# A change to a kernel

A Trainium2 kernel in raw Bass. Each change is traced through the code before it is run; then its result is given, and at the end why.

## The inputs

From the reference program:

~~~python
kernel_name = 'mk_gnn_resnorm_d2_gnn_r32_b1bfe8'
~~~

The reference program's inputs, by name, type and shape:

~~~text
x: float32 [3125, 16]
src: int32 [100000]
dst: int32 [100000]
edge_attr_16: float32 [100000, 16]
L0_gnn_W_msg: float32 [16, 256]
L0_gnn_b_msg: float32 [256]
L0_gnn_W_attn: float32 [16, 256]
L0_gnn_b_attn: float32 [256]
L1_gnn_eps1: float32 []
L1_gnn_w1a: float32 [16, 16]
L1_gnn_b1a: float32 [16]
L1_gnn_w1b: float32 [16, 16]
L1_gnn_b1b: float32 [16]
L1_gnn_eps2: float32 []
L1_gnn_w2a: float32 [16, 16]
L1_gnn_b2a: float32 [16]
L1_gnn_w2b: float32 [16, 16]
L1_gnn_b2b: float32 [16]
~~~

## The kernel

This version passes the check below. Parts that the changes do not touch are left out, as marked.

~~~python
from contextlib import ExitStack
import concourse.bass as bass
from concourse import mybir
F32 = mybir.dt.float32
BF16 = mybir.dt.bfloat16
FP16 = mybir.dt.float16
I32 = mybir.dt.int32
ALU = mybir.AluOpType
ACT = mybir.ActivationFunctionType
AX = mybir.AxisListType
P = 128
N = 3125
E = 100000
F = 16
C = F * F
NT = -(-N // P)
NP = NT * P
G = 8
GROUPS = (E + N * (G - 1)) // G
T = -(-GROUPS // (3 * P)) * 3
S = T * P
ROW = 102
KROWS = 100
SR = 256
SROWS = -(-E // SR)
STEPS = -(-(T + NT) // 4) * 4
WIN = 20
NW = NP // WIN
WG = 8
CW = WIN * NT
EU = 3
UNITS = -(-E // (EU * P))
ET = UNITS * EU
LOOPS = ((E // G) // (3 * P) + 1, T // 3)
JOINS = ((E // G // P + NT + 3) // 4, STEPS // 4)
CH = 3 * P
BIG = 1.0e30
FAR = 3.0e38
FLAG = N
PREP = 8
PP = 125
PC = E // PP // PREP
EPS = 1e-5
EXACT = 256
BLOCKS = [(n0, min(512, NP - n0)) for n0 in range(0, NP, 512)]
NB = len(BLOCKS)
assert GROUPS <= S and PP * PC * PREP == E and NW % WG == 0 and NW * WIN == NP
def ge(eng, sema, value):
    if not isinstance(value, int) or value > 0:
        eng.wait_ge(sema, value)
def program(nc, x, src, dst, ef, w_msg, b_msg, w_att, b_att, gin, out):
    with ExitStack() as ctx:
        def sem(name):
            return ctx.enter_context(nc.semaphore(name))
        def sb(name, shape, dt, at=ctx):
            return at.enter_context(nc.sbuf_tensor(name, shape, dt))
        def dram(name, shape, dt):
            return nc.dram_tensor(name, shape, dt).ap()
# ... lines 59 to 66 left out
        fence_d = dram("fence_d", (S + 1,), BF16)
        left_d = dram("left_d", (NW, P, CW), BF16)
        extra_d = dram("extra_d", (3 * F, NP), F32)
        group_sums = dram("group_sums", (T, P, 3 * C), F32)
        bank = [ctx.enter_context(nc.psum_tensor(f"bank{i}", [P, 512], F32)) for i in range(8)]
# ... lines 72 to 74 left out
        iotaf = sb("iotaf", [P, P], F32)
        iota_key = sb("iota_key", [P, CW], FP16)
        iota_lo = sb("iota_lo", [P, P], FP16)
        ones_row = sb("ones_row", [1, P], F32)
        w500 = sb("w500", [P, NW], F32)
        wst = sb("wst", [KROWS, 2 * C], BF16)
        own_t = sb("own_t", [P, T], F32)
# ... lines 82 to 84 left out
        step_w128 = sb("step_w128", [P, STEPS], F32)
        win_unit = sb("win_unit", [1, NW + 1], I32)
        kb = sb("kb", [P, ET], F32)
        lo = sb("lo", [P, ET], BF16)
# ... lines 89 to 108 left out
        rl_i = sb("rl_i", [1, SROWS], I32, search)
        rl_f = sb("rl_f", [1, max(SROWS, 3 * (NW + 1) + 2)], F32, search)
        rl_b = sb("rl_b", [P, SROWS], F32, search)
        less = sb("less", [P, NT, SROWS], BF16, search)
# ... lines 113 to 169 left out
        st2 = sb("st2", [P, NT], F32, level2)
        level2.close()
        levels.close()
        levelx = ExitStack()
        x_sb = sb("x_sb", [P, NT, F], F32, levelx)
        sum0 = sb("sum0", [P, NT, F], F32, levelx)
        square0 = sb("square0", [P, NT, F], F32, levelx)
        levelx.close()
        ginx = ExitStack()
        cnt = sb("cnt", [P, NT, NP], BF16, ginx)
        hot_lo = sb("hot_lo", [P, EU, P], BF16, ginx)
        hot_sq = sb("hot_sq", [P, EU - 1, P], BF16, ginx)
        minus_lo = sb("minus_lo", [P, ET], F32, ginx)
        hot_key = sb("hot_key", [P, EU, CW], BF16, ginx)
        one_col = sb("one_col", [P, 1], F32, ginx)
        zero_b = sb("zero_b", [P, CW], BF16, ginx)
        xs = sb("xs", [P, NT, 3, F], BF16, ginx)
        xr = sb("xr", [P, NT, F], F32, ginx)
        xt = sb("xt", [F, 2, 512], F32, ginx)
        agg = sb("agg", [3 * F, 2, 512], F32, ginx)
        ut = sb("ut", [F, 2, 512], F32, ginx)
        gw = sb("gw", [3 * F, 2, F], F32, ginx)
        gwe = sb("gwe", [F, 2, F], F32, ginx)
        gb = sb("gb", [F, 2, F], F32, ginx)
        gba = sb("gba", [F, 2], F32, ginx)
        gbb = sb("gbb", [1, 2, F], F32, ginx)
        geps = sb("geps", [F, 2], F32, ginx)
        left = sb("left", [P, CW], BF16, ginx)
        left_any = sb("left_any", [P, CW], BF16, ginx)
        left_p = sb("left_p", [P, 1], F32, ginx)
        left_1 = sb("left_1", [1, 1], F32, ginx)
        flag = sb("flag", [1, 1], I32, ginx)
        left_sums = sb("left_sums", [3 * F, WIN], F32, ginx)
        extra = sb("extra", [3 * F, 512], F32, ginx)
        hn = sb("hn", [P, NT, F], F32, ginx)
        hn2 = sb("hn2", [P, NT, F], F32, ginx)
        ginx.close()
        (const_ready, pool_step, dve_step, in_x, in_last, in_src, pad_out, last_ready, last_bcast, rows_found, search_in,
         start_ready, start_turned, start_kept, start_out, row_in, row_ready, row_out, nm_in, nm_turned, scatter_ready,
         scattered, table_in, carry_ready, carry_turned, carry_scanned, carry_back, owner_ready, owner_out, owner_in,
         fence_ready, fence_out, owners_turned, tables_ready, w_in, w_split, w_out, wk_ready, wk_bcast, er_in, er_ready,
         er_turned, fill_ready, rows_high, rows_resid, rows_mid, rows_done, x_out, pre_fill, flag_done, tr_done, eft_done,
         mm_done, p1, p2, p3, exp_done, p5, sum_done, mtr_done, mev_done, sev_done, fence_in, scan_done, back_done, scans_ready, mc_done,
         mtb_done, sub_done, wexp_done, wmul_done, own_done, node_ps, node_add, ln_var, ln_sd, x1_ready, hot_ready,
         hot_used, win_ps, win_ev, gin_in, xs_ready, conv_ps, conv_ev, xt_ps, xt_ev, hid_ps, hid_ev, map2, lsm_e, lsm_s,
         lsm_l, y_ready, out_done, zero_ready, x_zero, lo_ready, sq_done, left_ready, left_or, left_out, left_past, any_ready, any_turned, flag_ready, zeros_out,
         left_in, left_ps, left_kept, sums_out, extra_in, agg_ready) = [sem(n) for n in (
             "const_ready pool_step dve_step in_x in_last in_src pad_out last_ready last_bcast rows_found search_in "
             "start_ready start_turned start_kept start_out row_in row_ready row_out nm_in nm_turned scatter_ready "
             "scattered table_in carry_ready carry_turned carry_scanned carry_back owner_ready owner_out owner_in "
             "fence_ready fence_out owners_turned tables_ready w_in w_split w_out wk_ready wk_bcast er_in er_ready "
             "er_turned fill_ready rows_high rows_resid rows_mid rows_done x_out pre_fill flag_done tr_done eft_done "
             "mm_done p1 p2 p3 exp_done p5 sum_done mtr_done mev_done sev_done fence_in scan_done back_done scans_ready mc_done "
             "mtb_done sub_done wexp_done wmul_done own_done node_ps node_add ln_var ln_sd x1_ready hot_ready "
             "hot_used win_ps win_ev gin_in xs_ready conv_ps conv_ev xt_ps xt_ev hid_ps hid_ev map2 lsm_e lsm_s "
             "lsm_l y_ready out_done zero_ready x_zero lo_ready sq_done left_ready left_or left_out left_past any_ready any_turned flag_ready zeros_out left_in left_ps left_kept sums_out extra_in agg_ready").split()]
        ef_ld = [sem(f"ef_ld{i}") for i in range(2)]
        rows_out = [sem(f"rows_out{i}") for i in range(2)]
        blk_in = [sem(f"blk_in{i}") for i in range(3)]
        h_in = [sem(f"h_in{i}") for i in range(3)]
        spill_out = [sem(f"spill_out{i}") for i in range(3)]
        md_in = [sem(f"md_in{i}") for i in range(4)]
        def loops(eng):
            return eng.value_load(counts[0:1, 0:1], min_val=LOOPS[0] - 3, max_val=LOOPS[1] - 3) + 3
        def joins(eng):
            return eng.value_load(counts[0:1, 1:2], min_val=JOINS[0] - 3, max_val=JOINS[1] - 3) + 3
        def dense_windows(eng):
            return eng.value_load(counts[0:1, 2:3], min_val=0, max_val=NW - 1) + 1
        def window_units(engine, v):
            return nc.values_load_multi_w_load_instructions(win_unit[0:1, bass.ds(WG * v, WG + 1)], [engine], min_val=0,
                                                            max_val=UNITS - 1)[1]
        block = ctx.enter_context(nc.Block())
        @block.sync
        def _(sp):
            sp.wait_ge(const_ready, 4)
            with nc.allow_non_contiguous_dma(reason="the last destination of each search row"):
                sp.dma_start(rl_i[0:1, 0:SROWS - 1],
                             dst[0:(SROWS - 1) * SR].rearrange("(a r c) -> a r c", a=1, c=SR)[:, :, SR - 1]).then_inc(in_last, 16)
            last = E - (SROWS - 1) * SR
            sp.dma_start(dst_rows[0:SROWS - 1, :], dst[0:(SROWS - 1) * SR].rearrange("(r c) -> r c", c=SR)).then_inc(pad_out, 16)
            sp.dma_start(dst_rows[SROWS - 1:SROWS, 0:last], dst[(SROWS - 1) * SR:E].rearrange("(a c) -> a c", a=1)).then_inc(pad_out, 16)
            sp.dma_start(dst_rows[SROWS - 1:SROWS, last:SR], pads_i[0:1, 0:SR - last]).then_inc(pad_out, 16)
            sp.dma_start(x_table[0:N, :], x).then_inc(x_out, 16)
            sp.dma_start(x_table[FLAG:FLAG + N, :].rearrange("(p r) f -> p (r f)", p=PP), ones_t[:, :]).then_inc(x_out, 16)
            sp.dma_start(group_table.rearrange("(t p) k -> t (p k)", p=P), pads[0:T, 0:4 * P]).then_inc(x_out, 16)
            sp.dma_start(edge_rows[E:E + G, :].rearrange("(a e) r -> a (e r)", a=1),
                         pads[0:1, 0:G * ROW // 2].bitcast(BF16)).then_inc(x_out, 16)
            sp.wait_ge(start_kept, 1)
            sp.dma_start(start_row_d[0:NP].rearrange("(t p) -> t p", p=P), start_t[:, :]).then_inc(start_out, 16)
            sp.dma_start(start_row_d[NP:NP + 8].rearrange("(a p) -> a p", a=1), pad_end[0:1, :]).then_inc(start_out, 16)
            sp.wait_ge(start_out, 32)
            sp.dma_start(r_a[0:1, :], start_row_d.rearrange("(a p) -> a p", a=1)).then_inc(row_in, 16)
            sp.dma_start(r_b[0:1, :], start_row_d[1:NP + 1].rearrange("(a p) -> a p", a=1)).then_inc(row_in, 16)
            sp.wait_ge(row_ready, 1)
            sp.dma_start(g0_row_d.rearrange("(a p) -> a p", a=1), r_g[0:1, :]).then_inc(row_out, 16)
            sp.dma_start(slot_row_d.rearrange("(a p) -> a p", a=1), r_c[0:1, :]).then_inc(row_out, 16)
            sp.wait_ge(row_out, 32)
            sp.dma_start(nm4[:, 0, :], g0_row_d.rearrange("(t p) -> t p", p=P)).then_inc(nm_in, 16)
            sp.dma_start(nm4[:, 1, :], slot_row_d.rearrange("(t p) -> t p", p=P)).then_inc(nm_in, 16)
            sp.dma_start(nm4[:, 2, :], start_row_d[1:NP + 1].rearrange("(t p) -> t p", p=P)).then_inc(nm_in, 16)
            sp.dma_start(nm4[:, 3, :], start_row_d[0:NP].rearrange("(t p) -> t p", p=P)).then_inc(nm_in, 16)
# ... lines 271 to 280 left out
            def spill(t, b):
                sp.wait_ge(sev_done, t + 1)
                sp.dma_start(group_sums[bass.ds(t, 1)].rearrange("a p c -> p (a c)"), spb[:, b, :]).then_inc(spill_out[b], 16)
            for t in range(3):
                spill(t, t)
            n3 = loops(sp)
            with sp.Fori(1, n3) as i:
                for b in range(3):
                    spill(3 * i + b, b)
# ... lines 290 to 294 left out
            def load(k, b):
                ge(sp, node_ps, k - 3)
                sp.nop(nofuse=True)
                tile = sp.value_load(step_tile[0:1, bass.ds(k, 1)], min_val=0, max_val=T - 1)
                sp.dma_start(md[:, b, :], group_sums[bass.ds(tile, 1)].rearrange("a p c -> p (a c)")).then_inc(md_in[b], 16)
            for k in range(4):
                load(k, k)
            with sp.Fori(1, joins(sp)) as i:
                for b in range(4):
                    load(4 * i + b, b)
            sp.wait_ge(x_zero, 1)
            sp.dma_start(x_sb[:, 0:NT - 1, :], x[0:(NT - 1) * P, :].rearrange("(t p) f -> p t f", p=P)).then_inc(in_x, 16)
            sp.dma_start(x_sb[0:N - (NT - 1) * P, NT - 1, :], x[(NT - 1) * P:N, :]).then_inc(in_x, 16)
            sp.wait_ge(x1_ready, 1)
            for c in range(2):
# ... lines 310 to 313 left out
                sp.dma_start(gb[:, c, :], wb).then_inc(gin_in, 16)
                with nc.allow_non_contiguous_dma(reason="a bias of 16, one on each partition"):
                    sp.dma_start(gba[:, c:c + 1], ba.rearrange("(f a) -> f a", a=1)).then_inc(gin_in, 16)
                sp.dma_start(gbb[0:1, c, :], bb.rearrange("(a f) -> a f", a=1)).then_inc(gin_in, 16)
                sp.dma_start(geps[:, c:c + 1], eps.rearrange("(a f) -> a f", a=1).to_broadcast([F, 1])).then_inc(gin_in, 16)
            hw = dense_windows(sp)
            with sp.Fori(0, hw) as w:
                sp.wait_ge(left_ready, w + 1)
                sp.nop(nofuse=True)
                sp.dma_start(left_d[bass.ds(w, 1)].rearrange("a p c -> p (a c)"), left[:, :]).then_inc(left_out, 16)
            sp.wait_ge(flag_ready, 1)
            some = sp.value_load(flag[0:1, 0:1], min_val=0, max_val=1)
            with sp.If(some == 1):
                sp.wait_ge(left_out, 16 * hw + 16)
                sp.nop(nofuse=True)
                for k in range(NP // 200):
                    sp.dma_start(extra_d[:, k * 200:(k + 1) * 200], zero_b[0:3 * F, 0:400].bitcast(F32)).then_inc(zeros_out, 16)
                sp.wait_ge(zeros_out, 16 * (NP // 200))
                for c in range(2):
                    with sp.Fori(0, hw) as w:
                        sp.dma_start(left[:, :], left_d[bass.ds(w, 1)].rearrange("a p c -> p (a c)")).then_inc(left_in, 16)
                        sp.wait_ge(left_kept, hw * c + w + 1)
                        sp.nop(nofuse=True)
                        sp.dma_start(extra_d[:, bass.ds(w * WIN, WIN)], left_sums[:, :]).then_inc(sums_out, 16)
                        sp.wait_ge(sums_out, (hw * c + w) * 16 + 16)
                        sp.nop(nofuse=True)
                    for q, (n0, n) in enumerate(BLOCKS):
                        ge(sp, agg_ready, c * NB + q)
                        sp.dma_start(extra[:, 0:n], extra_d[:, n0:n0 + n]).then_inc(extra_in, 16)
            sp.wait_ge(y_ready, 1)
            sp.dma_start(out[0:(NT - 1) * P, :].rearrange("(t p) f -> p t f", p=P), hn[:, 0:NT - 1, :]).then_inc(out_done, 16)
            sp.dma_start(out[(NT - 1) * P:N, :], hn[0:N - (NT - 1) * P, NT - 1, :]).then_inc(out_done, 16)
            sp.wait_ge(out_done, 32)
        @block.gpsimd
        def _(pool):
            done = [0]
            def link(ins):
                done[0] += 1
                ins.then_inc(pool_step, 1)
                pool.wait_ge(pool_step, done[0])
            def iota(t, pattern, channel=0):
                link(pool.iota(t, pattern, base=0, channel_multiplier=channel, allow_small_or_imprecise_dtypes=True))
# ... lines 356 to 361 left out
            iota(iotaf[:, :], [[1, P]])
            iota(iota_key[:, :], [[1, CW]])
            iota(iota_lo[:, :], [[1, P]])
            iota(node_id[:, :], [[P, NT]], 1)
            iota(w500[:, :], [[CW, NW]])
            for m in (identf, identb):
                link(pool.memset(m[:, :], 0.0))
                link(pool.affine_select(out=m[:, :], in_=m[:, :], compare_op=ALU.not_equal, fill=1.0, base=0,
                                        pattern=[[-1, P]], channel_multiplier=1))
            pool.sem_inc(const_ready, 4)
            pool.memset(rows[:, :, :, 96:99], 1.0).then_inc(pre_fill, 1)
            pool.memset(rows[:, :, :, 99:100], 0.0).then_inc(pre_fill, 1)
# ... lines 374 to 387 left out
            link(pool.memset(er[:, 1, :, :], -4 * NP))
            pool.sem_inc(fill_ready, 3)
            pool.wait_ge(scatter_ready, 1)
            pool.wait_ge(x_out, 64)
            for t in range(NT):
                pool.indirect_dma_start(group_table, bass.IndirectOffsetOnAxis(ap=slot_i[:, t:t + 1], axis=0),
                                        pay[:, t, :], None, bounds_check=S - 1, oob_is_err=False).then_inc(scattered, 16)
            pool.wait_ge(tables_ready, 1)
            base = done[0]
            def fetch(t, b):
                ge(pool, tr_done, t - 2)
                pool.nop(nofuse=True)
                pool.tensor_copy(estc[:, b:b + 1], est_i[:, bass.ds(t, 1)]).then_inc(pool_step, 1)
                pool.wait_ge(pool_step, base + 1 if isinstance(t, int) and t == 0 else base + 2 * t)
                pool.nop(nofuse=True)
                pool.indirect_dma_start(blk[:, b, :, :].rearrange("p g r -> p (g r)"), None, edge_rows,
                                        bass.IndirectOffsetOnAxis(ap=estc[:, b:b + 1], axis=0)).then_inc(blk_in[b], 16)
            def gather(t, b, i):
                pool.wait_ge(blk_in[b], 16 * (i + 1))
                ge(pool, h_in[b], 16 * G * i)
                ge(pool, p1, G * (t - 2))
                pool.nop(nofuse=True)
                srcs = blk[:, b, :, :].rearrange("p g r -> p (g r)").bitcast(I32)\
                    .rearrange("p (g r) -> p g r", g=G)[:, :, KROWS // 2]
                pool.tensor_tensor(idxi[:, b, :], srcs, empty[:, bass.ds(t * G, G)], ALU.add).then_inc(pool_step, 1)
                pool.wait_ge(pool_step, base + 2 * t + 3)
                pool.nop(nofuse=True)
                for j in range(G):
                    pool.indirect_dma_start(hb[:, b, j, :], None, x_table,
# ... lines 417 to 420 left out
            for t in range(3):
                fetch(t + 1, (t + 1) % 3)
                gather(t, t, 0)
            with pool.Fori(1, n3) as i:
                for b in range(3):
                    fetch(3 * i + b + 1, (b + 1) % 3)
# ... lines 427 to 429 left out
            pool.nop(nofuse=True)
            pool.memset(x_sb[:, :, :], 0.0).then_inc(x_zero, 1)
        @block.tensor
        def _(pe):
# ... lines 434 to 460 left out
            def turn(t, b):
                pe.wait_ge(flag_done, t + 1)
                ge(pe, eft_done, t)
                for j in range(G):
                    mm = pe.transpose(turned[0:KROWS, j * P:(j + 1) * P], blk[:, b, j, 0:KROWS], identb[:, :])
                mm.then_inc(tr_done, 1)
            def message(t, b, j):
                if j == 0:
                    pe.wait_ge(eft_done, t + 1)
                ge(pe, p1, G * t + j - 3)
                pe.matmul(bank[j % 4][:, :], eft[:, b, j, :], wst[:, :], start=True, stop=True).then_inc(mm_done, 1)
            def total(t, b, j):
                if j == 0:
                    ge(pe, sev_done, t)
                if j % 4 == 0:
                    pe.wait_ge(p5, 2 * t + j // 4 + 1)
                mm = pe.matmul(bank[5][:, :], identf[:, :], em[:, b, j, :, :].rearrange("p a c -> p (a c)"),
                               start=(j == 0), stop=(j == G - 1))
                if j == G - 1:
                    mm.then_inc(sum_done, 1)
            def turn_max(t, b):
                pe.wait_ge(p2, 4 * t + 4)
                ge(pe, mev_done, t)
                for h in range(2):
                    mm = pe.transpose(bank[6][:, h * P:(h + 1) * P], spb[:, b, h * P:(h + 1) * P], identf[:, :])
                mm.then_inc(mtr_done, 1)
            def step(t, b, before=3, left=3):
                def totals(*slots):
                    for j in slots:
                        if before >= 2:
                            total(t - 2, (b + 1) % 3, j)
# ... lines 492 to 525 left out
            def turn_back(k, b):
                pe.wait_ge(mc_done, k + 1)
                ge(pe, sub_done, k - 3)
                for h in range(2):
                    mm = pe.transpose(bank[b][:, h * P:(h + 1) * P], mc[:, b, h, :], identf[:, :])
                mm.then_inc(mtb_done, 1)
            def to_nodes(k, b):
                pe.wait_ge(wmul_done, k + 1)
                ge(pe, node_add, k - 3)
                pe.matmul(bank[4 + b][:, :], own_hot[:, b, :], md[:, b, C:3 * C], start=True, stop=True).then_inc(node_ps, 1)
            def join(k, b, more=True):
                if more:
                    turn_back(k + 2, (b + 2) % 4)
                to_nodes(k, b)
# ... lines 540 to 546 left out
            for b in range(4):
                join(4 * n4 - 4 + b, b, b < 2)
            pe.wait_ge(zero_ready, 1)
            def windows(v):
                units = window_units(mybir.EngineType.PE, v)
                for b in range(WG):
                    w = WG * v + b
                    ge(pe, win_ev, w - 3)
                    ge(pe, left_past, w - 3)
                    pe.nop(nofuse=True)
                    pe.matmul(bank[b % 4][:, 0:CW], zero_b[:, 0:P], zero_b[:, :], start=True, stop=False)
                    with pe.Fori(units[b], units[b + 1] + 1) as i:
                        for q in range(EU):
                            if q == 1:
                                pe.wait_ge(lo_ready, i + w + 2)
                            pe.wait_ge(hot_ready, EU * (i + w) + q + 1)
                            pe.matmul(bank[b % 4][:, 0:CW], hot_lo[:, q, :], hot_key[:, q, :], start=False, stop=False).then_inc(hot_used, 1)
                    pe.matmul(bank[b % 4][:, 0:CW], zero_b[:, 0:P], zero_b[:, :], start=False, stop=True).then_inc(win_ps, 1)
            windows(0)
            with pe.Fori(1, NW // WG) as v:
                windows(v)
            pe.wait_ge(any_ready, 1)
            pe.transpose(bank[6][0:1, 0:P], left_p[:, :], identf[:, :]).then_inc(any_turned, 1)
            pe.wait_ge(flag_ready, 1)
            some = pe.value_load(flag[0:1, 0:1], min_val=0, max_val=1)
            def left_products(c):
                with pe.If(some == 1):
                    hw = dense_windows(pe)
                    with pe.Fori(0, hw) as w:
                        pe.wait_ge(left_in, (hw * c + w) * 16 + 16)
                        for h in range(NT):
                            mm = pe.matmul(bank[6][0:3 * F, 0:WIN], xs[:, h, :, :].rearrange("p a f -> p (a f)"),
                                           left[:, :].rearrange("p (n h) -> p h n", h=NT)[:, h, :], start=(h == 0), stop=(h == NT - 1))
                        mm.then_inc(left_ps, 1)
            pe.wait_ge(win_ev, NW)
            pe.wait_ge(gin_in, 16 * 16)
            def neighbours(c, q):
                k, (n0, n) = c * NB + q, BLOCKS[q]
                ge(pe, xt_ev, k - 1)
                for t in range(n0 // P, (n0 + n) // P):
                    mm = pe.transpose(bank[k % 2][0:F, t * P - n0:t * P - n0 + P], (x1, hn)[c][:, t, :], identf[:, :])
                mm.then_inc(xt_ps, 1)
                ge(pe, conv_ev, k - 1)
                for h in range(NT):
                    mm = pe.matmul(bank[2 + k % 2][0:3 * F, 0:n], xs[:, h, :, :].rearrange("p a f -> p (a f)"), cnt[:, h, n0:n0 + n],
                                   start=(h == 0), stop=(h == NT - 1))
                mm.then_inc(conv_ps, 1)
            def map_first(c, q):
                k, (n0, n) = c * NB + q, BLOCKS[q]
                pe.wait_ge(conv_ev, k + 1)
                pe.wait_ge(agg_ready, k + 1)
                pe.wait_ge(xt_ev, k + 1)
                ge(pe, hid_ev, k - 1)
                pe.matmul(bank[4 + k % 2][0:F, 0:n], gw[:, c, :], agg[:, k % 2, 0:n], start=True, stop=False)
                pe.matmul(bank[4 + k % 2][0:F, 0:n], gwe[:, c, :], xt[:, k % 2, 0:n], start=False, stop=True).then_inc(hid_ps, 1)
            def map_second(c, q):
                k, (n0, n) = c * NB + q, BLOCKS[q]
                pe.wait_ge(hid_ev, k + 1)
                for t in range(n0 // P, (n0 + n) // P):
                    pe.matmul(bank[7][:, t * F:(t + 1) * F], ut[:, k % 2, t * P - n0:(t + 1) * P - n0], gb[:, c, :], start=True, stop=False)
                    mm = pe.matmul(bank[7][:, t * F:(t + 1) * F], ones_row[0:1, :], gbb[0:1, c, :], start=False, stop=True)
                mm.then_inc(map2, 1)
# ... lines 609 to 619 left out
        def _(act):
# ... lines 621 to 662 left out
            def flags(t, b, i):
                act.wait_ge(blk_in[b], 16 * (i + 1))
                act.nop(nofuse=True)
                act.activation(blk[:, b, :, KROWS - 1], empty[:, bass.ds(t * G, G)], ACT.Copy).then_inc(flag_done, 1)
            def keep_turned(t, b):
                act.wait_ge(tr_done, t + 1)
                ge(act, mm_done, G * (t - 2))
                act.activation(eft[:, b, :, :].rearrange("p g e -> p (g e)"), turned[0:KROWS, :], ACT.Copy).then_inc(eft_done, 1)
            def exps(t, b):
                for q in range(2):
                    act.wait_ge(p3, 2 * t + q + 1)
                    act.activation(em[:, b, 4 * q:4 * q + 4, 0, :], em[:, b, 4 * q:4 * q + 4, 0, :], ACT.Exp).then_inc(exp_done, 1)
            def keep_max(t, b):
                act.wait_ge(mtr_done, t + 1)
                act.nop(nofuse=True)
                act.activation(mt[:, :, bass.ds(t * P, P)], bank[6][:, 0:2 * P].rearrange("p (h g) -> p h g", h=2),
                               ACT.Copy).then_inc(mev_done, 1)
            def keep_sums(t, b, i):
                act.wait_ge(sum_done, t + 1)
                ge(act, spill_out[b], 16 * i)
                act.activation(spb[:, b, C:3 * C], bank[5][:, :], ACT.Copy).then_inc(sev_done, 1)
            def step(t, b, i, before=3, left=3):
                if left >= 2:
                    keep_turned(t + 2, (b + 2) % 3)
                if before >= 1:
                    keep_max(t - 1, (b + 2) % 3)
                if before >= 2:
                    keep_sums(t - 2, (b + 1) % 3, i - 1 if b < 2 else i)
                exps(t, b)
                if left >= 3:
                    flags(t + 3, b, i + 1)
# ... lines 694 to 710 left out
            def maxima(k, b):
                ge(act, mtb_done, k - 3)
                act.nop(nofuse=True)
                tile = act.value_load(step_tile[0:1, bass.ds(k, 1)], min_val=0, max_val=T - 1)
                act.nop(nofuse=True)
                act.activation(mc[:, b, :, :], mt[:, :, bass.ds(tile * P, P)], ACT.Copy).then_inc(mc_done, 1)
            def factors(k, b):
                act.wait_ge(sub_done, k + 1)
                act.activation(md[:, b, 0:C], md[:, b, 0:C], ACT.Exp).then_inc(wexp_done, 1)
# ... lines 720 to 732 left out
            act.activation(st2[:, :], st1[:, :], ACT.Sqrt).then_inc(ln_sd, 1)
            act.wait_ge(zero_ready, 1)
            act.sem_inc(lo_ready, 1)
            def keep_counts(w, b):
                act.wait_ge(win_ps, w + 1)
                act.nop(nofuse=True)
                act.activation(cnt[:, :, bass.ds(w * WIN, WIN)],
                               bank[b][:, 0:CW].rearrange("p (n h) -> p h n", h=NT), ACT.Copy).then_inc(win_ev, 1)
            def windows(v, first=False):
                units = window_units(mybir.EngineType.Activation, v)
                for b in range(WG):
                    w = WG * v + b
                    with act.Fori(units[b], units[b + 1] + 1) as i:
                        act.wait_ge(lo_ready, i + w + 1)
                        act.nop(nofuse=True)
                        for q in range(1, EU):
                            act.activation(hot_sq[:, q - 1, :], iota_lo[:, :], ACT.Square,
                                           bias=minus_lo[:, bass.ds(EU * i + q, 1)]).then_inc(sq_done, 1)
                        act.wait_ge(sq_done, (EU - 1) * (i + w + 1))
                        act.wait_ge(hot_used, EU * (i + w + 1))
                        act.activation(hot_lo[:, 1:EU, :], hot_sq[:, :, :], ACT.Relu, bias=one_col[:, :], scale=-1.0).then_inc(lo_ready, 1)
                    if b >= 1 or not first:
                        keep_counts(w - 1, (b + 3) % 4)
# ... lines 756 to 775 left out
            act.wait_ge(lsm_e, 2)
            act.activation(st2[:, :], st1[:, :], ACT.Ln).then_inc(lsm_l, 1)
            act.wait_ge(ln_var, 2)
            act.activation(st2[:, :], st1[:, :], ACT.Sqrt).then_inc(ln_sd, 1)
        @block.vector
        def _(dve):
            done = [0]
            def link(ins):
                done[0] += 1
                ins.then_inc(dve_step, 1)
                dve.wait_ge(dve_step, done[0])
# ... lines 787 to 796 left out
            def split_rows(c):
                b = c % 2
                dve.wait_ge(rows_high, c + 1)
                ge(dve, rows_mid, c)
                ge(dve, rows_done, 2 * c)
                dve.tensor_tensor(resid[:, :, :], ef_in[:, b, :, :], rows[:, b, :, 0:F], ALU.subtract).then_inc(rows_resid, 1)
                dve.tensor_copy(rows[:, b, :, :].rearrange("p e r -> p (e r)").bitcast(I32)
                                .rearrange("p (e r) -> p e r", e=PC)[:, :, KROWS // 2], src_i[:, c, :]).then_inc(rows_done, 1)
                dve.wait_ge(rows_mid, c + 1)
                dve.tensor_tensor(rows[:, b, :, 5 * F:6 * F], resid[:, :, :], rows[:, b, :, 3 * F:4 * F],
                                  ALU.subtract).then_inc(rows_done, 1)
            for c in range(3):
                split_rows(c)
# ... lines 810 to 845 left out
            link(dve.tensor_tensor(win_unit[:, :], wq, wt, ALU.subtract))
            link(dve.tensor_tensor(r_g[:, :], r_g[:, :], r_b[:, :], ALU.subtract))
            dve.tensor_tensor(r_c[:, :], r_c[:, :], r_g[:, :], ALU.add).then_inc(row_ready, 1)
            split_rows(4)
# ... lines 850 to 856 left out
            link(dve.tensor_copy(step_win[:, :], kwin[:, :]))
            link(dve.tensor_tensor(kst[:, :], kst[:, :], kwin[:, :], ALU.subtract))
            link(dve.tensor_scalar(step_tile[:, :], kst[:, :], last_tile[:, 0:1], None, ALU.min))
            dve.tensor_scalar(kwin[:, :], kwin[:, :], float(P), None, ALU.mult).then_inc(wk_ready, 1)
# ... lines 861 to 868 left out
            link(dve.tensor_copy(wh[:, 0, :], wf[:, :]))
            link(dve.tensor_tensor(wf[:, :], wf[:, :], wh[:, 0, :], ALU.subtract))
            link(dve.tensor_copy(wh[:, 1, :], wf[:, :]))
            dve.tensor_tensor(wh[:, 2, :], wf[:, :], wh[:, 1, :], ALU.subtract).then_inc(w_split, 1)
            dve.wait_ge(er_in, 96)
            link(dve.tensor_scalar(eh[:, :, :], er[:, 0, :, :], 7, None, ALU.arith_shift_right))
# ... lines 875 to 898 left out
            link(dve.tensor_copy(own_t[:, :], gm[:, 0, :]))
            link(dve.tensor_tensor(gid[:, :], gid[:, :], gm[:, 3, :], ALU.subtract))
            link(dve.scalar_tensor_tensor(out=estf[:, :], in0=gid[:, :], scalar=float(G), in1=gm[:, 1, :], op0=ALU.mult, op1=ALU.add))
            link(dve.memset(est_i[:, T:T + 1], 0))
# ... lines 903 to 915 left out
            for c in range(2):
                dve.wait_ge(rows_out[c], 16 * PREP // 2)
            dve.sem_inc(tables_ready, 1)
            n3 = loops(dve)
            n4 = joins(dve)
            with dve.Fori(n3, T // 3 + 1) as i:
                for h in range(2):
                    dve.tensor_scalar(mt[:, h, bass.ds((i - 1) * CH, CH)], w500[:, 0:1].to_broadcast([P, CH]), 0.0, -BIG,
                                      ALU.mult, ALU.add)
            def scores(t, b, i):
                dve.wait_ge(h_in[b], 16 * G * (i + 1))
                ge(dve, sum_done, t - 2)
                for j in range(G):
                    dve.wait_ge(mm_done, G * t + j + 1)
                    dve.tensor_tensor(em[:, b, j, :, :].rearrange("p a (i o) -> p a i o", i=F),
                                      bank[j % 4][:, :].rearrange("p (a i o) -> p a i o", a=2, i=F),
                                      hb[:, b, j, :].unsqueeze(1).unsqueeze(3).to_broadcast([P, 2, F, F]),
                                      ALU.mult).then_inc(p1, 1)
            def weigh(t, b, q):
                dve.wait_ge(exp_done, 2 * t + q + 1)
                dve.tensor_tensor(em[:, b, 4 * q:4 * q + 4, 1, :], em[:, b, 4 * q:4 * q + 4, 1, :],
                                  em[:, b, 4 * q:4 * q + 4, 0, :], ALU.mult).then_inc(p5, 1)
            def step(t, b, i, before=3):
# ... lines 939 to 951 left out
                for q in range(2):
                    dve.tensor_tensor(em[:, b, 4 * q:4 * q + 4, 0, :], em[:, b, 4 * q:4 * q + 4, 0, :],
                                      spb[:, b, 0:C].unsqueeze(1).to_broadcast([P, 4, C]), ALU.subtract).then_inc(p3, 1)
            for t in range(3):
                step(t, t, 0, t)
            with dve.Fori(1, n3) as i:
                for b in range(3):
                    step(3 * i + b, b, i)
# ... lines 960 to 963 left out
            for h in range(2):
                dve.tensor_tensor_scan(mt[:, h, 0:CH], fence[:, 0:CH], mt[:, h, 0:CH], 0.0, ALU.add, ALU.max).then_inc(scan_done, 1)
            with dve.Fori(1, n3) as i:
                for h in range(2):
                    dve.wait_ge(scan_done, 2 * i + h - 1)
                    dve.nop(nofuse=True)
                    part = mt[:, h, bass.ds(i * CH, CH)]
                    dve.tensor_tensor_scan(part, fence[:, bass.ds(i * CH, CH)], part, mt[:, h, bass.ds(i * CH - 1, 1)],
                                           ALU.add, ALU.max).then_inc(scan_done, 1)
            dve.wait_ge(scan_done, 2 * n3)
            dve.nop(nofuse=True)
            for h in range(2):
                dve.tensor_tensor_scan(mt[:, h, ::-1], fence[:, S:0:-1], mt[:, h, ::-1], 0.0, ALU.add, ALU.max).then_inc(back_done, 1)
            dve.wait_ge(back_done, 2)
            dve.sem_inc(scans_ready, 1)
            link(dve.memset(acc[:, :, :], 0.0))
            def tile_factors(k, b, i):
                tile = dve.value_load(step_tile[0:1, bass.ds(k, 1)], min_val=0, max_val=T - 1)
                ge(dve, node_ps, k - 3)
                dve.nop(nofuse=True)
                dve.tensor_scalar(own_hot[:, b, :], iotaf[:, :], step_w128[:, bass.ds(k, 1)], own_t[:, bass.ds(tile, 1)],
                                  ALU.add, ALU.is_equal).then_inc(own_done, 1)
                dve.wait_ge(md_in[b], 16 * (i + 1))
                dve.wait_ge(mtb_done, k + 1)
                dve.tensor_tensor(md[:, b, 0:C], md[:, b, 0:C], bank[b][:, 0:C], ALU.subtract).then_inc(sub_done, 1)
            def scale(k, b):
                dve.wait_ge(wexp_done, k + 1)
                dve.wait_ge(own_done, k + 1)
                sums = md[:, b, C:3 * C].rearrange("p (a c) -> p a c", a=2)
                dve.tensor_tensor(sums, sums, md[:, b, 0:C].unsqueeze(1).to_broadcast([P, 2, C]), ALU.mult).then_inc(wmul_done, 1)
            def add_nodes(k, b):
                win = dve.value_load(step_win[0:1, bass.ds(k, 1)], min_val=0, max_val=NT)
                dve.wait_ge(node_ps, k + 1)
                ge(dve, node_add, k)
                dve.nop(nofuse=True)
                node = acc[:, bass.ds(win, 1), :].rearrange("p a c -> p (a c)")
                dve.tensor_tensor(node, node, bank[4 + b][:, :], ALU.add).then_inc(node_add, 1)
            def join(k, b, i):
                tile_factors(k, b, i)
                if not isinstance(k, int) or k >= 1:
                    scale(k - 1, (b + 3) % 4)
                if not isinstance(k, int) or k >= 2:
                    add_nodes(k - 2, (b + 2) % 4)
            for k in range(4):
                join(k, k, 0)
            with dve.Fori(1, n4) as i:
                for b in range(4):
                    join(4 * i + b, b, i)
            scale(4 * n4 - 1, 3)
            for b in (2, 3):
                add_nodes(4 * n4 - 4 + b, b)
            dve.wait_ge(node_add, 4 * n4)
            den = acc[:, 0:NT, 0:C]
            num = acc[:, 0:NT, C:2 * C]
            link(dve.tensor_scalar(den, den, 0.5, None, ALU.max))
            link(dve.reciprocal(den, den))
            link(dve.tensor_tensor(num, num, den, ALU.mult))
            link(dve.tensor_reduce(sum0[:, :, :], num.rearrange("p t (i o) -> p t o i", i=F), AX.X, ALU.add))
            dve.wait_ge(in_x, 32)
            link(dve.tensor_tensor(sum0[:, :, :], sum0[:, :, :], x_sb[:, :, :], ALU.add))
            def layernorm(result, v, square, n, ready):
                link(dve.tensor_reduce(st1[:, :], v[:, :, :], AX.X, ALU.add))
                link(dve.tensor_scalar(st1[:, :], st1[:, :], 1.0 / F, None, ALU.mult))
                link(dve.tensor_tensor(v[:, :, :], v[:, :, :], st1[:, :].unsqueeze(2).to_broadcast([P, NT, F]), ALU.subtract))
                link(dve.tensor_tensor(square[:, :, :], v[:, :, :], v[:, :, :], ALU.mult))
                link(dve.tensor_reduce(st1[:, :], square[:, :, :], AX.X, ALU.add))
                link(dve.tensor_scalar(st1[:, :], st1[:, :], 1.0 / F, EPS, ALU.mult, ALU.add))
                dve.sem_inc(ln_var, 1)
                dve.wait_ge(ln_sd, n)
                link(dve.reciprocal(st2[:, :], st2[:, :]))
                link(dve.tensor_tensor(result[:, :, :], v[:, :, :], st2[:, :].unsqueeze(2).to_broadcast([P, NT, F]), ALU.mult))
                dve.sem_inc(ready, 1)
            layernorm(x1, sum0, square0, 1, x1_ready)
            link(dve.memset(one_col[:, :], 1.0))
            link(dve.tensor_scalar(minus_lo[:, :], lo[:, :], -1.0, None, ALU.mult))
            link(dve.memset(left_any[:, :], 0.0))
            dve.memset(zero_b[:, :], 0.0).then_inc(zero_ready, 1)
            dve.sem_inc(hot_used, EU)
            dve.sem_inc(left_out, 16)
            hw = dense_windows(dve)
            def keep_left(w, b):
                with dve.If(w < hw):
                    dve.wait_ge(win_ev, w + 1)
                    dve.wait_ge(left_out, w * 16 + 16)
                    dve.wait_ge(left_or, w)
                    dve.nop(nofuse=True)
                    dve.tensor_tensor(left[:, :].rearrange("p (n h) -> p n h", h=NT),
                                      bank[b][:, 0:CW].rearrange("p (n h) -> p n h", h=NT),
                                      cnt[:, :, bass.ds(w * WIN, WIN)].rearrange("p h n -> p n h"), ALU.subtract).then_inc(left_ready, 1)
                    dve.wait_ge(left_ready, w + 1)
                    dve.scalar_tensor_tensor(out=left_any[:, :], in0=left[:, :], scalar=0.0, in1=left_any[:, :],
                                             op0=ALU.not_equal, op1=ALU.max).then_inc(left_or, 1)
                dve.sem_inc(left_past, 1)
            def windows(v, first=False):
                units = window_units(mybir.EngineType.DVE, v)
                for b in range(WG):
                    w = WG * v + b
                    with dve.Fori(units[b], units[b + 1] + 1) as i:
                        for q in range(EU):
                            dve.wait_ge(hot_used, EU * (i + w) + q + 1)
                            dve.nop(nofuse=True)
                            if q == 0:
                                dve.tensor_scalar(hot_lo[:, 0, :], iota_lo[:, :], minus_lo[:, bass.ds(EU * i, 1)], 0.0,
                                                  ALU.add, ALU.is_equal)
                            dve.tensor_scalar(hot_key[:, q, :], iota_key[:, :], w500[:, bass.ds(w, 1)],
                                              kb[:, bass.ds(EU * i + q, 1)], ALU.add, ALU.is_equal).then_inc(hot_ready, 1)
                    if b >= 1 or not first:
                        keep_left(w - 1, (b + 3) % 4)
            windows(0, True)
            with dve.Fori(1, NW // WG) as v:
                windows(v)
            keep_left(NW - 1, 3)
            dve.wait_ge(left_or, hw)
            dve.tensor_reduce(left_p[:, :], left_any[:, :], AX.X, ALU.max).then_inc(any_ready, 1)
            dve.wait_ge(any_turned, 1)
            link(dve.tensor_reduce(left_1[:, :], bank[6][0:1, 0:P], AX.X, ALU.max))
            dve.tensor_copy(flag[:, :], left_1[:, :]).then_inc(flag_ready, 1)
            dve.wait_ge(flag_ready, 1)
            some = dve.value_load(flag[0:1, 0:1], min_val=0, max_val=1)
            def add_left(c):
                with dve.If(some == 1):
                    with dve.Fori(0, hw) as w:
                        dve.wait_ge(left_ps, hw * c + w + 1)
                        dve.tensor_copy(left_sums[:, :], bank[6][0:3 * F, 0:WIN]).then_inc(left_kept, 1)
                    for q, (n0, n) in enumerate(BLOCKS):
                        k = c * NB + q
                        dve.wait_ge(conv_ev, k + 1)
                        dve.wait_ge(extra_in, 16 * (k + 1))
                        dve.tensor_tensor(agg[:, k % 2, 0:n], agg[:, k % 2, 0:n], extra[:, 0:n], ALU.add).then_inc(agg_ready, 1)
                with dve.If(some == 0):
                    dve.sem_inc(agg_ready, NB)
            dve.wait_ge(win_ev, NW)
            dve.wait_ge(gin_in, 16 * 16)
            link(dve.tensor_scalar(geps[:, :], geps[:, :], 1.0, None, ALU.add))
            for c in range(2):
                link(dve.tensor_scalar(gwe[:, c, :], gwe[:, c, :], geps[:, c:c + 1], None, ALU.mult))
            hps = bank[7][:, 0:NT * F].rearrange("p (t f) -> p t f", f=F)
            for c, feat in enumerate((x1, hn)):
                link(dve.tensor_copy(xs[:, :, 0, :], feat[:, :, :]))
                link(dve.tensor_tensor(xr[:, :, :], feat[:, :, :], xs[:, :, 0, :], ALU.subtract))
                link(dve.tensor_copy(xs[:, :, 1, :], xr[:, :, :]))
                dve.tensor_tensor(xs[:, :, 2, :], xr[:, :, :], xs[:, :, 1, :], ALU.subtract).then_inc(xs_ready, 1)
                add_left(c)
                dve.wait_ge(map2, (c + 1) * NB)
                if c == 0:
                    link(dve.tensor_scalar(hn[:, :, :], hps, 0.0, None, ALU.max))
            link(dve.tensor_copy(hn2[:, :, :], hps))
            link(dve.tensor_reduce(st1[:, :], hn2[:, :, :], AX.X, ALU.max))
            dve.tensor_tensor(hn2[:, :, :], hn2[:, :, :], st1[:, :].unsqueeze(2).to_broadcast([P, NT, F]),
                              ALU.subtract).then_inc(lsm_e, 1)
            dve.wait_ge(lsm_s, 1)
            dve.tensor_reduce(st1[:, :], hn[:, :, :], AX.X, ALU.add).then_inc(lsm_e, 1)
            dve.wait_ge(lsm_l, 1)
            link(dve.tensor_tensor(hn2[:, :, :], hn2[:, :, :], st2[:, :].unsqueeze(2).to_broadcast([P, NT, F]), ALU.subtract))
            link(dve.tensor_tensor(hn2[:, :, :], hn2[:, :, :], x1[:, :, :], ALU.add))
            layernorm(hn, hn2, hn, 2, y_ready)
def kernel(**inputs):
    import numpy as np
    import concourse.bacc as bacc
    from concourse.bass_utils import run_bass_kernel_spmd
    nc = bacc.Bacc("TRN2", target_bir_lowering=False, num_devices=1)
    arrays, a = {}, {}
    for name, value in inputs.items():
# ... lines 1127 to 1130 left out
        a[name] = nc.dram_tensor(f"in_{name}", v.shape, mybir.dt.from_np(v.dtype), kind="ExternalInput").ap()
    out = nc.dram_tensor("out_0", (N, F), F32, kind="ExternalOutput").ap()
# ... lines 1133 to 1138 left out
~~~

## The check

Each version is built for the chip and then run in the instruction-level simulator with its race detector on. The run must end, and the outputs must be finite and agree with the reference within bounds. A version can fail by a data race, a semaphore race, a deadlock, NaN or inf, wrong values, a read of memory that it has not written, or a refusal by the build. The simulator fills memory that was never written with NaN and refuses most reads of bytes that still belong to an earlier tile.

## Change 1, to the kernel above

~~~diff
--- before.py
+++ after.py
@@ -212,7 +212,7 @@
          mm_done, p1, p2, p3, exp_done, p5, sum_done, mtr_done, mev_done, sev_done, fence_in, scan_done, back_done, scans_ready, mc_done,
          mtb_done, sub_done, wexp_done, wmul_done, own_done, node_ps, node_add, ln_var, ln_sd, x1_ready, hot_ready,
          hot_used, win_ps, win_ev, gin_in, xs_ready, conv_ps, conv_ev, xt_ps, xt_ev, hid_ps, hid_ev, map2, lsm_e, lsm_s,
-         lsm_l, y_ready, out_done, zero_ready, x_zero, lo_ready, sq_done, left_ready, left_or, left_out, left_past, any_ready, any_turned, flag_ready, zeros_out,
+         lsm_l, y_ready, out_done, zero_ready, x_zero, lo_ready, sq_done, left_round, left_ready, left_or, left_out, left_past, any_ready, any_turned, flag_ready, zeros_out,
          left_in, left_ps, left_kept, sums_out, extra_in, agg_ready) = [sem(n) for n in (
              "const_ready pool_step dve_step in_x in_last in_src pad_out last_ready last_bcast rows_found search_in "
              "start_ready start_turned start_kept start_out row_in row_ready row_out nm_in nm_turned scatter_ready "
@@ -222,7 +222,7 @@
              "mm_done p1 p2 p3 exp_done p5 sum_done mtr_done mev_done sev_done fence_in scan_done back_done scans_ready mc_done "
              "mtb_done sub_done wexp_done wmul_done own_done node_ps node_add ln_var ln_sd x1_ready hot_ready "
              "hot_used win_ps win_ev gin_in xs_ready conv_ps conv_ev xt_ps xt_ev hid_ps hid_ev map2 lsm_e lsm_s "
-             "lsm_l y_ready out_done zero_ready x_zero lo_ready sq_done left_ready left_or left_out left_past any_ready any_turned flag_ready zeros_out left_in left_ps left_kept sums_out extra_in agg_ready").split()]
+             "lsm_l y_ready out_done zero_ready x_zero lo_ready sq_done left_round left_ready left_or left_out left_past any_ready any_turned flag_ready zeros_out left_in left_ps left_kept sums_out extra_in agg_ready").split()]
         ef_ld = [sem(f"ef_ld{i}") for i in range(2)]
         rows_out = [sem(f"rows_out{i}") for i in range(2)]
         blk_in = [sem(f"blk_in{i}") for i in range(3)]
@@ -1043,19 +1043,16 @@
             hw = dense_windows(dve)
             def keep_left(w, b):
                 with dve.If(w < hw):
-                    dve.wait_ge(win_ev, w + 1)
+                    dve.wait_ge(win_ps, w + 1)
                     dve.wait_ge(left_out, w * 16 + 16)
-                    dve.wait_ge(left_or, w)
-                    dve.nop(nofuse=True)
-                    dve.tensor_tensor(left[:, :].rearrange("p (n h) -> p n h", h=NT),
-                                      bank[b][:, 0:CW].rearrange("p (n h) -> p n h", h=NT),
-                                      cnt[:, :, bass.ds(w * WIN, WIN)].rearrange("p h n -> p n h"), ALU.subtract).then_inc(left_ready, 1)
+                    dve.tensor_copy(left[:, :], bank[b][:, 0:CW]).then_inc(left_round, 1)
+                    dve.wait_ge(left_round, w + 1)
+                    dve.tensor_tensor(left[:, :], bank[b][:, 0:CW], left[:, :], ALU.subtract).then_inc(left_ready, 1)
                     dve.wait_ge(left_ready, w + 1)
                     dve.scalar_tensor_tensor(out=left_any[:, :], in0=left[:, :], scalar=0.0, in1=left_any[:, :],
                                              op0=ALU.not_equal, op1=ALU.max).then_inc(left_or, 1)
                 dve.sem_inc(left_past, 1)
-            def windows(v, first=False):
-                units = window_units(mybir.EngineType.DVE, v)
+            def windows(v, units, dense):
                 for b in range(WG):
                     w = WG * v + b
                     with dve.Fori(units[b], units[b + 1] + 1) as i:
@@ -1067,12 +1064,15 @@
                                                   ALU.add, ALU.is_equal)
                             dve.tensor_scalar(hot_key[:, q, :], iota_key[:, :], w500[:, bass.ds(w, 1)],
                                               kb[:, bass.ds(EU * i + q, 1)], ALU.add, ALU.is_equal).then_inc(hot_ready, 1)
-                    if b >= 1 or not first:
-                        keep_left(w - 1, (b + 3) % 4)
-            windows(0, True)
-            with dve.Fori(1, NW // WG) as v:
-                windows(v)
-            keep_left(NW - 1, 3)
+                    if dense:
+                        keep_left(w, b % 4)
+            with dve.Fori(0, NW // WG) as v:
+                units = window_units(mybir.EngineType.DVE, v)
+                with dve.If(WG * v >= hw):
+                    dve.sem_inc(left_past, WG)
+                    windows(v, units, False)
+                with dve.If(WG * v < hw):
+                    windows(v, units, True)
             dve.wait_ge(left_or, hw)
             dve.tensor_reduce(left_p[:, :], left_any[:, :], AX.X, ALU.max).then_inc(any_ready, 1)
             dve.wait_ge(any_turned, 1)
~~~

### Trace

**Step 1. The diff, hunk by hunk.**
- Hunks 1 and 2: one new semaphore `left_round`, at the same position in both the tuple and the name string (between `sq_done` and `left_ready`).
- Hunk 3, `keep_left`: the `win_ev` wait becomes `win_ps`; the `left_or` wait and a nop go; the `cnt` operand goes; a bf16 `tensor_copy` of bank `b` into `left` is added, then an in-place subtract. `windows` takes `units` and `dense`.
- Hunk 4: `keep_left(w, b % 4)` runs directly after window w's loop rather than one window later. One `Fori(0, NW // WG)` has two `If`s: the non-dense one adds WG to `left_past` first.

**Step 2. Names and sizes.** Both lists gain one entry at the same place, so the unpack matches. The two lists hold roughly 120 names, and the further lists add 17, under the 256 on the core, of which some are reserved. No SBUF or PSUM tensor is added. NW = 3200/20 = 160, CW = 20·25 = 500, NW // WG = 20.

**Step 3. Are the new operands legal and right?** `tensor_copy(left, bank[b][:, 0:CW])` reads 500 fp32 of PSUM, 2000 B in one bank, and writes bf16 to SBUF. The subtract takes one PSUM input and one SBUF input, within the one-PSUM-input rule for VectorE. Its output is exactly its second input's access pattern, with no shifted overlap, and a PSUM operand excludes the two-port modes. Formerly `left` was viewed as `(n h)` over the bank's `(n h)`, so the flat form has the same element order. The value is bank minus bf16(bank), where `cnt` was also the bf16 of the bank. The residual is unchanged.

**Step 4. Read after write on `left`.** The Trainium skill's VectorE page warns that DRAIN does not make a same-engine read-after-write safe. The copy increments `left_round`, and `dve.wait_ge(left_round, w + 1)` stands before the subtract. Dense windows are a prefix 0..hw-1, so w=0 waits 1 and w=hw-1 waits hw, one increment each. `left_ready` at w+1 likewise guards the `scalar_tensor_tensor`. These edges are present.

**Step 5. Does removing `wait_ge(left_or, w)` expose `left` or `left_any`?** The reader at w-1 is the `scalar_tensor_tensor`. After it the DVE issues window w's loop, at least one trip because the bound is `units[b + 1] + 1`. Those `hot_key` instructions increment `hot_ready`; PE waits on it, finishes, and increments `win_ps`; the copy waits for `win_ps` w+1. ScalarE/VectorE queues are strict FIFO on the skill's PSUM page, and the kernel depends on an earlier VectorE write being covered by a later increment: `hot_lo[:, 0, :]` has no increment of its own before PE uses it. So the old reader is behind the `hot_key` that PE used. For `left_any` the same chain separates consecutive updates. The DMA reading `left` is held by `left_out` at 16w+16: the initial 16, then one DMA per earlier window.

**Step 6. Deadlock at the earlier placement?** At w=0, DVE produces every hot tile of window 0, then waits `win_ps` 1. PE needs only `hot_ready` and ACT's `lo_ready` for window 0; ACT needs `hot_used`, starting at EU. None of these needs DVE to pass `keep_left(0)`. At w=4, PE needs `win_ev` 1 and `left_past` 1. ACT does `keep_counts(0)` after window 1's loop and DVE adds `left_past` after its work on window 0. Both precede. At w=159, DVE's last hot tiles precede its possible wait on `win_ps` 160. No cycle.

**Step 7. `left_past` accounting.** In a dense group all eight calls add 1, also for w >= hw. In a sparse group `sem_inc(left_past, WG)` adds 8 up front. With hw=1: group 0 gives 8, group 1 gives 16, and the total is 160. The early 8 permits bank reuse with no DVE read pending, since no window of that group is below hw. Earlier dense reads have passed their `left_ready` waits. For a dense w, bank w%4 is rewritten by window w+4, which needs `left_past` w+1; that increment follows completion of the subtract. `win_ev` separately protects ACT's reads.

**Step 8. Can ACT and VectorE read the same bank together?** `win_ev` w+1 formerly ordered ACT first. Now both sides wait on `win_ps` w+1. The skill's PSUM page says even ScalarE-read with VectorE-read on one bank and quadrant collides. Is there another order? Except for the last window, ACT calls `keep_counts(w)` only after its whole loop for window w+1. Take that loop at units 1, 2, 3 (w=0, about 640 edges per window, 384 per unit). The first trip, i=1 in window 1, needs `hot_used` >= 3·(1+1+1)=9: the initial 3 plus two trips of window 0, met without the new DVE read. The second trip needs 12, which requires PE to consume all three tiles of window 1's first trip. PE gets their `hot_key` only after DVE leaves `keep_left(0)`, beyond the `left_ready` wait that closes both PSUM reads. Thus DVE reads first and ACT second.

**Step 9. The limit of that chain.** If window w+1 has one unit trip only, ACT can reach `keep_counts(w)` once PE has finished w, concurrently with DVE's copy. That requires units[w+1] == units[w+2], hence a window of less than about 384 edges after a dense window. The average is 100000/156.25 = 640 edges; for evenly drawn destinations the spread is about 25. With such a draw the case does not arise. `setup_inputs` is not printed, so a skewed draw stays a risk. For w=7, ACT's group boundary changes nothing, since window 8's loop still comes first. Windows at or above hw have no DVE bank read.

**Step 10. Control flow and tail.** `window_units` sits in the `Fori` before both `If`s, so both bodies have its registers. The conditions are complementary. hw >= 1 makes group 0 dense. Removed nops stood before a dynamic `cnt` access that is gone; the new operands are static, as in the existing `left_ready` wait and its following instruction. The tail waits `left_or` hw, and `cnt` consumers still wait `win_ev` NW. SP reloads `left` only after `flag_ready`, later than every DVE read of it.

**Step 11. Weighing.** The riskiest new access is the DVE copy from bank w%4 beside ACT's `keep_counts(w)`. It is closed by ACT's `act.wait_ge(hot_used, EU * (i + w + 1))` on the second trip of the next window, provided that window spans two units. Every other edge holds. The forecast is a pass, with a bank conflict as the leading alternative.

Verdict before the run: it passes the check (chance of passing: 77 in 100).

### Result

The version passed the check.

## Why change 1 passed

A near version deadlocked:

~~~text
DeadlockException: Deadlock detected!
simulate(): machine quiescent with 8 timeline(s) still parked — deadlock:
  Core 0: DVE waits for ACT, ACT waits for PE, PE waits for DVE.
  The program has branches, so an instruction said to be still to come may never run.
  Core 0: DVE is stuck at I-7965 (FusedRegOps, just before kernel.py:1050): win_ev (Sem180) is 0 and must be >= 1. ACT I-4194 (Activation, kernel.py:739) would add 1, but comes 4 instructions after I-4187, where ACT is stuck; 15 more instructions would add to it.
[cut]
~~~

From that version to this one (the hunks that bear on the fault; 2 others are left out):

~~~diff
--- before.py
+++ after.py
@@ -1044,11 +1044,9 @@
             def keep_left(w, b):
                 with dve.If(w < hw):
-                    dve.wait_ge(win_ev, w + 1)
+                    dve.wait_ge(win_ps, w + 1)
                     dve.wait_ge(left_out, w * 16 + 16)
-                    dve.wait_ge(left_or, w)
-                    dve.nop(nofuse=True)
-                    dve.tensor_tensor(left[:, :].rearrange("p (n h) -> p n h", h=NT),
-                                      bank[b][:, 0:CW].rearrange("p (n h) -> p n h", h=NT),
-                                      cnt[:, :, bass.ds(w * WIN, WIN)].rearrange("p h n -> p n h"), ALU.subtract).then_inc(left_ready, 1)
+                    dve.tensor_copy(left[:, :], bank[b][:, 0:CW]).then_inc(left_round, 1)
+                    dve.wait_ge(left_round, w + 1)
+                    dve.tensor_tensor(left[:, :], bank[b][:, 0:CW], left[:, :], ALU.subtract).then_inc(left_ready, 1)
                     dve.wait_ge(left_ready, w + 1)
                     dve.scalar_tensor_tensor(out=left_any[:, :], in0=left[:, :], scalar=0.0, in1=left_any[:, :],
~~~

The easiest way to break this version was the new place of `keep_left(w, b % 4)`: DVE now drains window w before it builds any hot tile of window w+1. It holds because the first wait is `dve.wait_ge(win_ps, w + 1)`, which PE meets without any tile of window w+1.

The near version had the same placement but waited on `win_ev`. Its message shows DVE needing `win_ev` 1 while it is 0. The code explains the cycle: ACT adds it in `keep_counts(0)`, after its loop for window 1. That loop likely stops at `act.wait_ge(hot_used, EU * (i + w + 1))`. PE adds `hot_used` only after `hot_ready`, which DVE adds after leaving `keep_left(0)`.

The old wait existed because `cnt` was an operand. Now `dve.tensor_copy(left[:, :], bank[b][:, 0:CW])` forms the rounded counts itself, and `dve.wait_ge(left_round, w + 1)` protects the subtract that reads them.

The base kernel also waited on `win_ev`, but called `keep_left(w - 1, (b + 3) % 4)` after window w's hot tiles, so ACT could get through. The price of dropping the wait is that the order of ACT and DVE reads of one bank now rests on the next window taking at least two trips.

On a chip. No chip run of this version is shown, and a pass in the simulator leaves that open.

The trace in hindsight. The forecast was right. Steps 4, 6 and 8 decided it: the `left_round` wait, a DVE wait that needs only PE, and the ACT read held behind DVE's next tiles. Step 9 gives too little ground where it says of evenly drawn destinations "the case does not arise". N is 3125 and a window holds 20 nodes, so window 156 has 5 real nodes, about 160 edges, and windows 157 to 159 have none. A single trip after window 156 is therefore certain. Only `hw`, whose value is computed in left-out lines, keeps DVE's bank read away from there. The pass settles the waits and values for the test's inputs. It does not settle such a bank overlap for a larger `hw`, which is not run.

To carry over. When a consumer is moved ahead of the production of the next tiles, check that its wait can be met without those tiles. If a wait on another reader of the same PSUM bank is dropped, find what still orders the two reads, including at the padded last windows.
